# A change to a kernel

A Trainium2 kernel in raw Bass for eight cores. Each change is traced through the code before it is run; then its result is given, and at the end why.

## The inputs

From the reference program:

~~~python
kernel_name = 'mk_macaron_d1_jaxref_1024_bb3f45'
def setup_inputs(seed: int = 0):
    np.random.seed(seed)
    _w = jnp.asarray
    def _L0_attn_setup():
        import jax, jax.numpy as jnp
        import numpy as np
        B, S, E, H = (4, 4096, 1024, 16)
        D = E // H
        def _xavier(key, out_f, in_f):
            lim = float(np.sqrt(6.0 / (in_f + out_f)))
            return jax.random.uniform(key, (out_f, in_f), jnp.float32, -lim, lim)
        def _feature_map(t):
            return jax.nn.elu(t) + 1.0
        key = jax.random.key(seed)
        ks = jax.random.split(key, 9)
        x = jax.random.normal(ks[0], (B, S, E), jnp.float32)
        Wq = _xavier(ks[1], E, E)
        Wk = _xavier(ks[2], E, E)
        Wv = _xavier(ks[3], E, E)
        Wo = _xavier(ks[4], E, E)
        bq = jnp.zeros((E,), jnp.float32)
        bk = jnp.zeros((E,), jnp.float32)
        bv = jnp.zeros((E,), jnp.float32)
        bo = jnp.zeros((E,), jnp.float32)
        return {'x': x, 'Wq': Wq, 'bq': bq, 'Wk': Wk, 'bk': bk, 'Wv': Wv, 'bv': bv, 'Wo': Wo, 'bo': bo}
    _L0_attn_in = _L0_attn_setup()
    def _L0_ffn_setup():
        import jax, jax.numpy as jnp
        import numpy as np
        DIM = 1024
        MOE_HID = 512
        SHARED_HID = 2048
        N_EXPERTS = 16
        TOP_K = 2
        NORM_TOPK_PROB = True
        key = jax.random.key(seed)
        ks = jax.random.split(key, 9)
        s = 0.02
        x = jax.random.normal(ks[0], (2, 1024, DIM), dtype=jnp.float32)
        Wg = jax.random.normal(ks[1], (N_EXPERTS, DIM), dtype=jnp.float32) * s
        We_gate = jax.random.normal(ks[2], (N_EXPERTS, MOE_HID, DIM), dtype=jnp.float32) * s
        We_up = jax.random.normal(ks[3], (N_EXPERTS, MOE_HID, DIM), dtype=jnp.float32) * s
        We_down = jax.random.normal(ks[4], (N_EXPERTS, DIM, MOE_HID), dtype=jnp.float32) * s
        Ws_gate = jax.random.normal(ks[5], (SHARED_HID, DIM), dtype=jnp.float32) * s
        Ws_up = jax.random.normal(ks[6], (SHARED_HID, DIM), dtype=jnp.float32) * s
        Ws_down = jax.random.normal(ks[7], (DIM, SHARED_HID), dtype=jnp.float32) * s
        Wsg = jax.random.normal(ks[8], (1, DIM), dtype=jnp.float32) * s
        return {'x': x, 'Wg': Wg, 'We_gate': We_gate, 'We_up': We_up, 'We_down': We_down, 'Ws_gate': Ws_gate, 'Ws_up': Ws_up, 'Ws_down': Ws_down, 'Wsg': Wsg}
    _L0_ffn_in = _L0_ffn_setup()
    _d = {
        "L0_attn_x": _L0_attn_in["x"],
        "L0_attn_Wq": _L0_attn_in["Wq"],
        "L0_attn_bq": _L0_attn_in["bq"],
        "L0_attn_Wk": _L0_attn_in["Wk"],
        "L0_attn_bk": _L0_attn_in["bk"],
        "L0_attn_Wv": _L0_attn_in["Wv"],
        "L0_attn_bv": _L0_attn_in["bv"],
        "L0_attn_Wo": _L0_attn_in["Wo"],
        "L0_attn_bo": _L0_attn_in["bo"],
        "L0_ffn_Wg": _L0_ffn_in["Wg"],
        "L0_ffn_We_gate": _L0_ffn_in["We_gate"],
        "L0_ffn_We_up": _L0_ffn_in["We_up"],
        "L0_ffn_We_down": _L0_ffn_in["We_down"],
        "L0_ffn_Ws_gate": _L0_ffn_in["Ws_gate"],
        "L0_ffn_Ws_up": _L0_ffn_in["Ws_up"],
        "L0_ffn_Ws_down": _L0_ffn_in["Ws_down"],
        "L0_ffn_Wsg": _L0_ffn_in["Wsg"],
    }
    _x0 = _d["L0_attn_x"]
    _d["L0_attn_x"] = jax.random.normal(jax.random.fold_in(jax.random.key(seed), 1), (8, 2048, 1024), dtype=_x0.dtype)
    del _x0
    return _d
~~~

## The kernel

This version passes the check below. Parts that the changes do not touch are left out, as marked.

~~~python
import numpy as np
from contextlib import ExitStack
import concourse.bass as bass
import concourse.mybir as mybir
from concourse.bass_utils import run_bass_kernel_spmd
F32 = mybir.dt.float32
BF16 = mybir.dt.bfloat16
I32 = mybir.dt.int32
AF = mybir.ActivationFunctionType
ALU = mybir.AluOpType
AX = mybir.AxisListType
D = 1024
T = 2048
NTT = T // 128
NC = D // 128
NEXP = 16
HID = 512
SHID = 2048
NSTR = 3
NR = 47
PER = 16
SLOTS = NSTR * PER
LN_EPS = 1e-5
Z_EPS = 1e-6
FFN1, FFN2 = 0, 1
NYP = (4, 8)
LN_F1, LN_AT, LN_F2 = 0, 1, 2
LN_GROUPS = ([(0, 2), (2, 4), (4, 8), (8, 12), (12, 16)], [(t, t + 2) for t in range(0, 16, 2)],
             [(t, t + 4) for t in range(0, 16, 4)])
LN_G0 = (0, 5, 13)
SCRATCH = 4096
class Plan:
    def __init__(self, lead, tail):
# ... lines 34 to 41 left out
        self.S = {(u[1], u[2]): n for n, u in enumerate(self.units) if u[0] == "S"}
        self.R = {u[1]: n for n, u in enumerate(self.units) if u[0] == "R"}
        self.first = {self.S[7, b]: self.S[6, b] for b in range(4)} if len(tail) == 8 else {}
        self.G0, self.D0, self.A0, self.hslot, self.cons = [], [], [], [], []
        g = d = a = i = 0
        for n, u in enumerate(self.units):
# ... lines 48 to 56 left out
            elif n not in self.first.values():
                self.cons += [("add", a + o + 1) for o in range(8)]
                d += 8
                a += 8
        if len(tail) == 8:
            for n, u in enumerate(self.units):
                if u[0] == "S" and u[1] >= 6:
# ... lines 64 to 69 left out
P = [Plan("SSSS SSSS SS RRSRRSRRR SRSRRSRRSRRR SRSRRSRRSRRR SRRSRRRSRRRSRRRR SRRSRRRSRRRSRRRR",
# ... lines 71 to 73 left out
NU = len(P[0].units)
N_G = P[0].n_g
N_D = P[0].n_d
COMBINE = [
# ... lines 78 to 82 left out
SCALE = {(P[1].S[7, 1], 0): [0, 1], (P[1].S[7, 1], 1): [2, 3], (P[1].S[6, 2], 0): [4, 5], (P[1].S[6, 2], 1): [6, 7],
         (P[1].S[7, 2], 0): [8, 9], (P[1].S[7, 2], 1): [10], (P[1].S[6, 3], 0): [11], (P[1].S[6, 3], 1): [12, 13],
         (P[1].S[7, 3], 0): [14, 15]}
AUX = {
    FFN1: {(P[0].S[0, b], 0): [("lg", b)] for b in range(4)},
    FFN2: {(P[1].S[0, 0], 0): [("ln", 10)], (P[1].S[0, 0], 1): [("ln", 11)], (P[1].S[0, 0], 2): [("lg", 2)],
           **{(P[1].S[0, 1], j): [("ln", 12 + j)] for j in range(4)},
           (P[1].S[0, 2], 0): [("lg", 3)]},
}
for _b in range(3):
    for _j in range(4):
        AUX[FFN1].setdefault((P[0].S[0, _b], _j), []).append(("ln", 4 * _b + 4 + _j))
for _f in (FFN1, FFN2):
    AUX[_f][P[_f].S[1, 0], 3] = [("rank", 0)]
    AUX[_f][P[_f].S[1, 3], 1] = [("idx", 0)]
LG_UNIT = {FFN1: {P[0].S[0, b]: b for b in range(4)}, FFN2: {P[1].S[0, 0]: 2, P[1].S[0, 2]: 3}}
def build():
    nc = bass.Bass("TRN2", target_bir_lowering=False, dynamic_dma_scratch_size=SCRATCH)
    x_in = nc.dram_tensor("x_in", [T, D], F32, kind="ExternalInput")
    Wa = nc.dram_tensor("Wa", [4, 128, NC * D], F32, kind="ExternalInput")
    bq_c = nc.dram_tensor("bq_c", [128, NC], F32, kind="ExternalInput")
    b_r = nc.dram_tensor("b_r", [3, D], F32, kind="ExternalInput")
    wg_c = nc.dram_tensor("wg_c", [128, NC * 17], F32, kind="ExternalInput")
    We = [nc.dram_tensor(f"We{c}", [NEXP * 128, 4096], F32, kind="ExternalInput") for c in range(3)]
    Ws = nc.dram_tensor("Ws", [8 * 128, 6144], F32, kind="ExternalInput")
    out = nc.dram_tensor("out", [T, D], F32, kind="ExternalOutput")
    xnd = nc.dram_tensor("xnd", [T, D], BF16)
    ypair = nc.dram_tensor("ypair", [2 * T, D], F32)
    Wd = nc.dram_tensor("Wd", [NEXP * 128, 4096], BF16)
    with ExitStack() as ctx:
        top = [(nc.sbuf_base + 31) // 32 * 32]
        def sb(name, shape, dtype, at=None):
            n = int(np.prod(shape[1:])) * (2 if dtype == BF16 else 4)
            off = top[0] if at is None else at
            if at is None:
                top[0] = off + (n + 31) // 32 * 32
            return nc.alloc_sbuf_tensor_at(name, shape, dtype, offset=off)
        def sem(name):
            return ctx.enter_context(nc.semaphore(name))
        x_sb = sb("x_sb", [128, NTT, D], F32)
        xnT = sb("xnT", [128, NC, T], BF16)
        o_w3 = top[0]
        wst = [sb(f"wst{s}", [128, 3, 4096], BF16) for s in range(NSTR)]
        o_sl = top[0]
# ... lines 127 to 141 left out
        ones = sb("ones", [128, 128], BF16)
        wg = sb("wg", [128, NC, 17], BF16)
        tri = sb("tri", [128, 16, 16], BF16)
        c16 = sb("c16", [128, 16], F32)
        io48 = sb("io48", [128, 48], F32)
        io128 = sb("io128", [128, 128], BF16)
        tp1 = sb("tp1", [128, 16], F32)
        pcol = sb("pcol", [128, 1], F32)
        eps = sb("eps", [128, 1], F32)
        neg1 = sb("neg1", [128, 1], F32)
        bqs = sb("bqs", [128, NC], F32)
        wts = sb("wts", [128, 3, NTT], F32)
        thz = sb("thz", [128, NTT], F32)
        thd = sb("thd", [128, NTT], F32)
        dm = sb("dm", [128, NTT], F32)
        gat = sb("gat", [128, SLOTS], I32)
        sca = sb("sca", [128, SLOTS], I32)
        wli = sb("wli", [128, SLOTS], I32)
        bst = sb("bst", [128, 4, 12], F32)
        mv = sb("mv", [128, NTT, 2], F32)
        sd = sb("sd", [128, NTT], F32)
        rs = sb("rs", [128, NTT], F32)
        nb = sb("nb", [128, NTT], F32)
        den = sb("den", [128, 2, 16], F32)
        KVb = sb("KVb", [128, 8, 130], BF16)
        ksum = sb("ksum", [128, 8], F32)
        vadd = sb("vadd", [128, 8, 64], F32, o_sg)
        L17 = sb("L17", [128, NTT, 17], F32)
        o_w2 = o_w3 + 2 * 24576
        slab1 = sb("slab1", [128, 3, 2048], BF16, o_w2)
        hTx = sb("hTx", [128, 2, 2, 512], BF16, o_xg + 8192)
        xn = [sb(f"xn{j}", [128, D], BF16, o_y + 2048 * j) for j in range(8)]
        yp = [sb(f"yp{j}", [128, 2, D], F32, at) for j, at in enumerate(
            (o_xg, o_w2 + 16384, o_w3, o_w3 + 8192, o_w3 + 16384, o_w3 + 24576,
             o_w3 + 32768, o_w3 + 40960))]
        wo = sb("wo", [128, NC, D], BF16, o_w3)
        wq = sb("wq", [128, NC, D], BF16, o_w3 + 16384)
        wv = sb("wv", [128, NC, D], BF16, o_w3 + 32768)
        wk = sb("wk", [128, NC, D], BF16, o_w3 + 49152)
        bk2 = sb("bk2", [2, D], BF16, o_y + 8192)
        bvr = sb("bvr", [128, 16, 64], BF16, o_y + 10240)
        Vp = [sb(f"Vp{j}", [128, 16, 65], BF16, o_sl + 4096 + 2080 * j) for j in range(2)]
        Ks = sb("Ks", [128, 2, D], BF16, o_hts)
        ek = sb("ek", [128, 2, 512], BF16, o_sg)
        eq = sb("eq", [128, 2, 512], BF16, o_hts)
        rq = sb("rq", [128, 2, 512], BF16, o_hts + 2048)
        Ob = sb("Ob", [128, 16, 64], BF16, o_sg)
        QT = [sb("QT0", [128, NC, 512], BF16, o_xg), sb("QT1", [128, NC, 512], BF16, o_w2 + 16384)]
        OT = sb("OT", [128, 2, NC, 128], BF16, o_w2 + 12288)
        bor = sb("bor", [128, D], BF16, o_h)
        Aoh = sb("Aoh", [128, 32, 128], BF16, o_y)
        Bf = sb("Bf", [128, 32, 3, 48], BF16, o_y + 8192)
        gt1 = sb("gt1", [128, 16, 16], F32, o_y + 17408)
        gt2 = sb("gt2", [128, 16, 16], F32, o_y + 18432)
        cmp = sb("cmp", [128, 48, 16], BF16, o_y + 17408)
        oh1 = sb("oh1", [128, 16, 16], F32, o_y + 19456)
        oh2 = sb("oh2", [128, 16, 16], F32, o_y + 20480)
        M = sb("M", [128, 16, 16], BF16, o_y + 21504)
        ixs = sb("ixs", [128, 3, 48], F32, o_y + 22016)
        gv = sb("gv", [128, 4, 16], F32, o_y + 22592)
        gs = sb("gs", [128, 3, 32], F32, o_y + 22848)
        gj = sb("gj", [128, 3, 48], F32, o_y + 23232)
        pb = [ctx.enter_context(nc.psum_tensor(f"pb{i}", [128, 512], F32)) for i in range(8)]
        pT6 = pb[6][:, :].bitcast(BF16)
        pT7 = pb[7][:, :].bitcast(BF16)
        s_x = [sem(f"x_loaded{t}") for t in range(NTT)]
        s_c = sem("bq_loaded")
        s_wg = sem("wg_loaded")
        s_x1 = [sem(f"xn1_stored{j}") for j in range(8)]
        s_x2 = [sem(f"xn2_stored{j}") for j in range(6)]
        s_w = [[sem(f"w{s}{c}_loaded") for c in range(3)] for s in range(NSTR)]
        s_sl = [sem(f"slab_loaded{c}") for c in range(3)]
        s_sl1 = [sem(f"slab1_loaded{c}") for c in range(3)]
        s_ga = [sem(f"rows_gathered{j}") for j in range(4)]
        s_sc = [sem(f"y_scattered{j}") for j in range(3)]
        s_yp = [sem(f"ypair_loaded{j}") for j in range(8)]
        s_wa = [sem(f"attn_w_loaded{j}") for j in range(4)]
        s_bk = [sem("k_bias_loaded"), sem("v_bias_loaded")]
        s_bo = sem("o_bias_loaded")
        s_wd = [sem(f"down_w_copied{j}") for j in range(2)]
        s_out = [sem(f"out_stored{j}") for j in range(2)]
        p_set = sem("pool_consts")
        p_at = sem("attn_rows_set")
        p_xg = sem("rows_zeroed")
        p_bo = sem("o_bias_added")
        p_mx = sem("pair_summed")
        a_mx = sem("pair_scaled")
        e_ln = sem("xn_transposed")
        e_lg = sem("logits_done")
        e_rk = sem("ranks_done")
        e_ix = sem("slots_inverted")
        e_x = sem("rows_transposed")
        e_g = sem("gate_mm")
        e_u = sem("up_mm")
        e_h = sem("h_transposed")
        e_d = sem("down_mm")
        e_k = sem("k_mm")
        e_v = sem("v_mm")
        e_kv = sem("kv_mm")
        e_q = sem("q_mm")
        e_nm = sem("num_mm")
        e_ot = sem("o_transposed")
# ... lines 244 to 264 left out
        d_h = sem("h_done")
        d_ht = sem("hT_copied")
        d_ad = sem("x_plus_shared")
        d_c0 = sem("x_plus_first")
        d_cb = sem("x_plus_second")
        d_k = sem("k_features")
        d_kb = sem("kv_block_steps")
        d_ks = sem("k_sums")
        d_va = sem("v_bias_terms")
        d_q = sem("q_features")
        d_den = sem("den_steps")
        d_o = sem("o_scaled")
        d_at = sem("x_plus_attn")
        block = ctx.enter_context(nc.Block())
        NGATE = 50
        G_M, G_TH, G_WL, G_W, G_AB, G_IX = 12, 13, 25, 36, 43, 50
        CONSTS = 14
        def xcol(kc, t0, n):
            return xnT[:, kc, t0:t0 + n]
        def lg_ap(bank, b):
            return pb[bank][:, b * 68:(b + 1) * 68]
        def lg_bank(f, b):
            return (6, 0, 7, 7)[b] if f == FFN2 else 7
        def of_stream(j):
            return len(range(j, NR, NSTR))
        def sw(f, k):
            return 16 * (f * of_stream(k % NSTR) + k // NSTR + 1)
        def sl_count(f, g):
            return 16 * (f * 7 + (1 if g == 0 else g))
        def yp_count(f, t):
            return t // 4 + 1 if f == FFN1 else (4 if t % 8 < 4 else 0) + t // 8 + 1
        def slot(l, t):
            return t % (8, 4, 6)[l]
        def xnd_stored(e, f):
            for j, sm in enumerate((s_x1, s_x2)[f]):
                e.wait_ge(sm, 16 * len(range(j, NTT, (8, 6)[f])))
        def ln_bank(i):
            return pb[2 + i][:, :].bitcast(BF16) if i < 4 else pT6
        def ln_group(l, t):
            return [b for b, g in enumerate(LN_GROUPS[l]) if g[0] <= t < g[1]][0]
        def slab_of(f, g):
            return slab1 if g == 1 or (f == FFN2 and g == 7) else slab
        def hid(f, n, hc):
            j = P[f].hslot[n]
            return hTs[:, j, hc, :] if j < 2 else hTx[:, j - 2, hc, :]
        @block.tensor
        def _(e):
            def ln_tile(l, t):
                i = l * NTT + t
                e.wait_ge(a_xn, i + 1)
                if i > 4:
                    e.wait_ge(a_ln, i)
                pt = ln_bank(i)
                for kc in range(NC):
                    m = e.transpose(pt[:, kc * 128:(kc + 1) * 128], xn[slot(l, t)][:, kc * 128:(kc + 1) * 128],
                                    ident[:, :])
                m.then_inc(e_ln, 1)
            def logits(f, b):
                l = LN_F1 if f == FFN1 else LN_F2
                e.wait_ge(a_ln, l * NTT + 4 * b + 4)
                e.wait_ge(d_lc, f * 4 + b)
                bank = lg_bank(f, b)
                for t in range(4 * b, 4 * b + 4):
                    for kc in range(NC):
                        m = e.matmul(pb[bank][:, t * 17:(t + 1) * 17], xcol(kc, t * 128, 128), wg[:, kc, :],
                                     start=(kc == 0), stop=(kc == NC - 1))
                m.then_inc(e_lg, 1)
            def rank(f):
                e.wait_ge(d_g, f * NGATE + G_M)
                e.wait_ge(d_lc, f * 4 + 4)
                e.matmul(pb[7][:, 0:256], upper[:, :], M[:, :, :].rearrange("p t e -> p (t e)"),
                         start=True, stop=False, skip_group_check=True)
                for t in range(NTT):
                    m = e.matmul(pb[7][:, (t + 1) * 16:272], ones[:, :],
                                 bass.AP(M, t * 16, [[256, 128], [0, NTT - t], [1, 16]]),
                                 start=False, stop=(t == NTT - 1), skip_group_check=True)
                m.then_inc(e_rk, 1)
            def invert(f):
                e.wait_ge(d_g, f * NGATE + G_AB)
                for kt in range(32):
                    n = 96 if kt < 16 else 144
                    m = e.matmul(pb[7][:, 0:n], Aoh[:, kt, :],
                                 Bf[:, kt, :, :].rearrange("p a j -> p (a j)")[:, 0:n],
                                 start=(kt == 0), stop=(kt == 31), skip_group_check=True)
                m.then_inc(e_ix, 1)
            def aux(f, n, j):
                for kind, a in AUX[f].get((n, j), []):
                    if kind == "ln":
                        ln_tile(LN_F1 if f == FFN1 else LN_F2, a)
                    elif kind == "lg":
                        logits(f, a)
                    elif kind == "rank":
                        rank(f)
                    else:
                        invert(f)
            def rows_T(f, n):
                for k in P[f].rows.get(n, []):
                    if k == 0:
                        e.wait_ge(a_ln, (NTT if f == FFN1 else 3 * NTT))
                    e.wait_ge(a_xt, f * NR + k)
                    e.wait_ge(s_ga[k % 3], 16 * (f * of_stream(k % 3) + k // 3 + 1))
                    for kc in range(NC):
                        m = e.transpose(pT6[:, kc * 128:(kc + 1) * 128], xg[k % 3][:, kc * 128:(kc + 1) * 128],
                                        ident[:, :])
                    m.then_inc(e_x, 1)
            def h_T(f, n):
                if n and P[f].units[n - 1][0] == "R":
                    k = P[f].units[n - 1][1]
                    e.wait_ge(d_h, f * N_G + P[f].G0[n - 1] + 1)
                    e.wait_ge(d_ht, f * NR + k)
                    if k == 0:
                        e.wait_ge(d_g, f * NGATE + 44)
                    for kc in range(4):
                        m = e.transpose(pT7[:, kc * 128:(kc + 1) * 128], h_r[:, kc * 128:(kc + 1) * 128],
                                        ident[:, :])
                    m.then_inc(e_h, 1)
            def down_s(f, n, o0, o1):
                if n < 0 or P[f].units[n][0] != "S" or n in P[f].first.values():
                    return
                parts = [P[f].first[n], n] if n in P[f].first else [n]
                e.wait_ge(d_h, f * N_G + P[f].G0[n] + 2)
# ... lines 386 to 399 left out
            def down_r(f, n):
                if n < 0 or P[f].units[n][0] != "R":
                    return
                a = P[f].units[n][1]
                e.wait_ge(d_ht, f * NR + a + 1)
# ... lines 405 to 413 left out
            def slab_in(f, g, c):
                if g == 1:
                    e.wait_ge(s_sl1[c], 16 * (f + 1))
                elif f == FFN2 and g == 7:
                    e.wait_ge(s_sl1[c], 48)
                else:
                    e.wait_ge(s_sl[c], sl_count(f, g))
            def drained(f, q):
                if q >= 4:
                    who, cnt = P[f].cons[q - 4]
                    if who == "add":
                        e.wait_ge(d_ad, f * 256 + cnt)
                    else:
                        e.wait_ge(a_y, f * 2 * NR + cnt)
            def ffn(f):
                l = LN_F1 if f == FFN1 else LN_F2
                for n, (kind, a, b) in enumerate(P[f].units):
                    i = f * N_G + P[f].G0[n]
# ... lines 432 to 482 left out
            for t in range(4):
                ln_tile(LN_F1, t)
            ffn(FFN1)
            ln_tile(LN_AT, 0)
# ... lines 487 to 489 left out
            def kv(t):
                e.wait_ge(d_k, 2 * t + 2)
                e.wait_ge(a_v, 2 * t + 2)
                for pr in range(8):
                    bank = (4, 5, 7)[pr // 3]
                    c0 = (pr % 3) * 130
                    m = e.matmul(pb[bank][:, c0:c0 + 130], Ks[:, t % 2, pr * 128:(pr + 1) * 128],
                                 Vp[t % 2][:, 2 * pr:2 * pr + 2, :].rearrange("p a b -> p (a b)"),
                                 start=(t == 0 and pr % 3 == 0), stop=(t == NTT - 1), skip_group_check=True)
                m.then_inc(e_kv, 1)
# ... lines 500 to 529 left out
            def q_mm(i):
                blk, qc = divmod(i, NC)
                if i == 0:
                    e.wait_ge(s_wa[2], 16)
                    e.wait_ge(d_k, 2 * NTT)
                    e.wait_ge(a_ek, 2 * NTT)
                if i >= 2:
                    e.wait_ge(a_rq, i - 1)
                for kc in range(NC):
                    m = e.matmul(pb[i % 2][:, :], wq[:, kc, qc * 128:(qc + 1) * 128], xcol(kc, blk * 512, 512),
                                 start=(kc == 0), stop=(kc == NC - 1))
                m.then_inc(e_q, 1)
            def num(t):
                blk = t // 4
                e.wait_ge(d_kb, 13)
                e.wait_ge(d_q, 8 * blk + 8)
                if t:
                    e.wait_ge(d_o, 3 * t)
                for pr in range(8):
                    bank = 2 + pr // 3
                    c0 = (pr % 3) * 130
                    m = e.matmul(pb[bank][:, c0:c0 + 130], QT[blk % 2][:, pr, (t % 4) * 128:(t % 4) * 128 + 128],
                                 KVb[:, pr, :], start=True, stop=True)
                m.then_inc(e_nm, 1)
            def out_T(t):
                e.wait_ge(d_o, 3 * t + 3)
                if t:
                    e.wait_ge(a_ot, t)
                of = Ob[:, :, :].rearrange("p h c -> p (h c)")
                for kc in range(NC):
                    m = e.transpose(pT6[:, kc * 128:(kc + 1) * 128], of[:, kc * 128:(kc + 1) * 128], ident[:, :])
                m.then_inc(e_ot, 1)
            def proj(t):
                e.wait_ge(a_ot, t + 1)
                if t == 0:
                    e.wait_ge(s_wa[3], 16)
                for n in range(2):
                    if t:
                        e.wait_ge(d_at, 2 * t - 1 + n)
                    bank = (5, 7)[n]
                    for kc in range(NC):
                        m = e.matmul(pb[bank][:, :], OT[:, t % 2, kc, :], wo[:, kc, n * 512:(n + 1) * 512],
                                     start=(kc == 0), stop=(kc == NC - 1))
                    m.then_inc(e_wo, 1)
            for i in range(NC):
                q_mm(i)
            for t in range(NTT):
                num(t)
                if t in (10, 14):
                    e.wait_ge(a_ot, t)
                    logits(FFN2, (t - 10) // 4)
                if t < 12:
                    q_mm(8 + 2 * t)
                    q_mm(9 + 2 * t)
                if t >= 6:
                    e.wait_ge(a_ot, t)
                    if t == 10:
                        e.wait_ge(d_lc, 5)
                    ln_tile(LN_F2, t - 6)
                if t:
                    proj(t - 1)
                if t >= 6:
                    e.wait_ge(a_ln, 2 * NTT + t - 5)
                out_T(t)
            proj(NTT - 1)
            e.wait_ge(d_at, 2 * NTT)
            e.wait_ge(d_o, 3 * NTT)
            e.wait_ge(a_rq, 32)
            e.wait_ge(d_lc, 6)
            ffn(FFN2)
            down_s(FFN2, NU - 1, 0, 8)
        @block.scalar
        def _(e):
            def std(l, b):
                s = slice(*LN_GROUPS[l][b])
                e.wait_ge(d_mv, l * NTT + s.stop)
                e.activation(sd[:, s], mv[:, s, 1], AF.Sqrt,
                             bias=eps[:, :]).then_inc(a_sq, 1)
            def norm(l, t):
                i = l * NTT + t
                e.wait_ge(d_rs, LN_G0[l] + ln_group(l, t) + 1)
                if l == LN_F1 and t >= 8:
                    e.wait_ge(e_ln, i - 7)
                    e.wait_ge(s_x1[t % 8], 16)
                if l == LN_AT:
                    e.wait_ge(e_ln, i - 3)
                if l == LN_F2:
                    e.wait_ge(e_ln, i - 5 if t >= 6 else 2 * NTT)
                    if t >= 6:
                        e.wait_ge(s_x2[t % 6], 16 * (t // 6))
                e.activation(xn[slot(l, t)][:, :], x_sb[:, t, :], AF.Identity, bias=nb[:, t:t + 1],
                             scale=rs[:, t:t + 1]).then_inc(a_xn, 1)
            def ln_copy(l, t):
                i = l * NTT + t
                e.wait_ge(e_ln, i + 1)
                e.activation(xnT[:, :, t * 128:(t + 1) * 128], ln_bank(i).rearrange("p (c t) -> p c t", t=128),
                             AF.Copy).then_inc(a_ln, 1)
            def tanh_z(f, b):
                e.wait_ge(d_lc, f * 4 + b + 1)
                e.activation(thz[:, 4 * b:4 * b + 4], L17[:, 4 * b:4 * b + 4, 16], AF.Tanh,
                             scale=0.5).then_inc(a_tz, 1)
            def tanh_d(f):
                e.wait_ge(d_g, f * NGATE + G_TH)
                e.activation(thd[:, :], dm[:, :], AF.Tanh, scale=0.5).then_inc(a_td, 1)
            def aux(f, n, j):
                for kind, a in AUX[f].get((n, j), []):
                    if kind == "ln":
                        ln_copy(LN_F1 if f == FFN1 else LN_F2, a)
            def silu(i):
                e.wait_ge(e_g, i + 1)
                if i >= 2:
                    e.wait_ge(d_h, i - 1)
                e.activation(sg[:, i % 2, :], pb[0][:, :], AF.Silu).then_inc(a_sg, 1)
            def y_copy(f, n):
                if n >= 0 and P[f].units[n][0] == "R":
                    k = P[f].units[n][1]
                    if k >= 3:
                        e.wait_ge(s_sc[k % 3], 16 * (f * of_stream(k % 3) + k // 3))
                    for o in range(2):
                        q = P[f].D0[n] + o
                        e.wait_ge(e_d, f * N_D + q + 1)
                        e.activation(y[k % 3][:, o * 512:(o + 1) * 512], pb[2 + q % 4][:, :],
                                     AF.Copy).then_inc(a_y, 1)
            def scale_pairs(f, n, hc):
                for t in SCALE.get((n, hc), []) if f == FFN2 else []:
                    e.wait_ge(s_yp[t % NYP[f]], 32 * yp_count(f, t))
                    e.wait_ge(d_g, f * NGATE + G_W)
                    for k in range(2):
                        e.activation(yp[t % NYP[f]][:, k, :], yp[t % NYP[f]][:, k, :], AF.Copy,
                                     scale=wts[:, k, t:t + 1]).then_inc(a_mx, 1)
            def ffn(f):
                for n, (kind, a, b) in enumerate(P[f].units):
# ... lines 662 to 665 left out
                    if first and b < 3:
                        norm(LN_F1, 4 * b + 6)
                    if kind == "S":
                        aux(f, n, 1)
                        if first and b < 3:
                            norm(LN_F1, 4 * b + 7)
                        y_copy(f, n - 1)
                        scale_pairs(f, n, 0)
# ... lines 674 to 681 left out
                    if first and b < 2:
                        std(LN_F1, b + 3)
                        norm(LN_F1, 4 * b + 8)
                        norm(LN_F1, 4 * b + 9)
                    if f == FFN2 and kind == "S" and a == 0 and b == 0:
                        for t in range(12, 16):
                            norm(LN_F2, t)
                    for k in P[f].rows.get(n, []):
                        e.wait_ge(e_x, f * NR + k + 1)
# ... lines 691 to 699 left out
            for b in range(2):
                std(LN_F1, b)
                for t in (2 * b, 2 * b + 1):
                    norm(LN_F1, t)
                for t in (2 * b, 2 * b + 1):
                    ln_copy(LN_F1, t)
            std(LN_F1, 2)
            norm(LN_F1, 4)
            norm(LN_F1, 5)
            ffn(FFN1)
            ln_copy(LN_AT, 0)
            e.wait_ge(p_at, 3)
            for t in range(NTT):
                for n in range(2):
# ... lines 714 to 717 left out
                    else:
                        e.wait_ge(d_h, N_G)
                    e.activation(ek[:, n, :], pb[n][:, :], AF.Exp, bias=neg1[:, :]).then_inc(a_ek, 1)
                for n in range(2):
                    e.wait_ge(e_v, 2 * t + n + 1)
# ... lines 723 to 732 left out
            def q_act(i):
                if i >= 2:
                    e.wait_ge(d_q, i - 1)
                else:
                    e.wait_ge(e_kv, NTT)
                qc = i % NC
                e.wait_ge(e_q, i + 1)
                e.wait_ge(s_c, 16)
                e.activation(eq[:, i % 2, :], pb[i % 2][:, :], AF.Exp, bias=bqs[:, qc:qc + 1]).then_inc(a_eq, 1)
                e.activation(rq[:, i % 2, :], pb[i % 2][:, :], AF.Relu, bias=bqs[:, qc:qc + 1]).then_inc(a_rq, 1)
            for i in range(NC):
                q_act(i)
            for t in range(NTT):
# ... lines 746 to 748 left out
                if t >= 5:
                    norm(LN_F2, t - 5)
                if t >= 6:
                    ln_copy(LN_F2, t - 6)
                e.wait_ge(e_ot, t + 1)
                if t >= 2:
                    e.wait_ge(e_wo, 2 * (t - 1))
                e.activation(OT[:, t % 2, :, :].rearrange("p c t -> p (c t)"), pT6, AF.Copy).then_inc(a_ot, 1)
                if t in (10, 14):
                    tanh_z(FFN2, (t - 10) // 4)
                if t % 4 == 0 and t:
                    std(LN_F2, t // 4 - 1)
            norm(LN_F2, 11)
            std(LN_F2, 3)
            ffn(FFN2)
            y_copy(FFN2, NU - 1)
        @block.vector
        def _(e):
            def stats(l, t):
                i = l * NTT + t
                if l == LN_F1:
                    e.wait_ge(s_x[t], 16)
                if l == LN_AT:
                    e.wait_ge(d_cb, t + 1)
                if l == LN_F2:
                    e.wait_ge(d_at, 2 * t + 2)
                if i >= 4:
                    e.wait_ge(d_mv, i - 3)
                for c in range(2):
                    e.bn_stats(bst[:, t % 4, 6 * c:6 * c + 6], x_sb[:, t, c * 512:(c + 1) * 512]).then_inc(d_st, 1)
                e.wait_ge(d_st, 2 * i + 2)
                if l and t == 0:
                    e.wait_ge(a_sq, LN_G0[l])
                e.bn_aggr(mv[:, t, :], bst[:, t % 4, :]).then_inc(d_mv, 1)
            def scales(l, b):
                i = LN_G0[l] + b
                s = slice(*LN_GROUPS[l][b])
                e.wait_ge(a_sq, i + 1)
                if l:
                    e.wait_ge(a_xn, l * NTT)
                e.reciprocal(rs[:, s], sd[:, s]).then_inc(d_rc, 1)
                e.wait_ge(d_rc, i + 1)
                e.scalar_tensor_tensor(nb[:, s], mv[:, s, 0], -1.0, rs[:, s], op0=ALU.mult, op1=ALU.mult
                                       ).then_inc(d_rs, 1)
            def logits_copy(f, b):
                e.wait_ge(e_lg, f * 4 + b + 1)
                if f:
                    e.wait_ge(d_g, NGATE)
                    e.wait_ge(a_tz, 4)
                e.tensor_copy(L17[:, 4 * b:4 * b + 4, :].rearrange("p t e -> p (t e)"),
                              lg_ap(lg_bank(f, b), b)).then_inc(d_lc, 1)
            def sig(f, b):
                e.wait_ge(a_tz, f * 4 + b + 1)
                if f:
                    e.wait_ge(d_ad, 256)
                e.tensor_scalar(wts[:, 2, 4 * b:4 * b + 4], thz[:, 4 * b:4 * b + 4], 0.25, 0.25,
                                op0=ALU.mult, op1=ALU.add).then_inc(d_sig, 1)
# ... lines 806 to 808 left out
            def over_e(j):
                return bass.AP(gv, j * 16, [[64, 128], [1, 16], [0, 16]])
            def top_first(f):
                g = f * NGATE
# ... lines 813 to 844 left out
            sl, tl, rr = gs[:, 0, :], gs[:, 1, :], gs[:, 2, :]
            ej, wf, sm = gj[:, 0, :], gj[:, 1, :], gj[:, 2, :]
            e3, w3, m3 = [gj[:, j, :].rearrange("p (s i) -> p s i", i=16) for j in range(3)]
            BIG = 12582912.0
# ... lines 849 to 908 left out
            def tile_hot(f):
                g = f * NGATE
                e.wait_ge(d_g, g + 33)
                xnd_stored(e, f)
                e.tensor_tensor(Bf[:, :, 2, :], bass.AP(io48, 0, [[48, 128], [0, 32], [1, 48]]),
                                bass.AP(gs, 32, [[96, 128], [1, 32], [0, 48]]), op=ALU.is_equal).then_inc(d_g, 1)
            def tile_fields(f):
                g = f * NGATE
                e.wait_ge(d_g, g + 37)
                for k in range(2):
                    op = e.tensor_tensor(Bf[:, 16 * k:16 * k + 16, 0, :], Bf[:, 16 * k:16 * k + 16, 2, :],
                                         bass.AP(tp1, 0, [[16, 128], [1, 16], [0, 48]]), op=ALU.mult)
                op.then_inc(d_g, 1)
                e.tensor_scalar(Bf[:, :, 1, :], Bf[:, :, 2, :], pcol[:, :], None, op0=ALU.mult).then_inc(d_g, 1)
            def row_hot(f, q):
                g = f * NGATE
                e.wait_ge(d_g, g + 34)
                xnd_stored(e, f)
                e.tensor_tensor(Aoh[:, 8 * q:8 * q + 8, :], bass.AP(io128, 0, [[128, 128], [0, 8], [1, 128]]),
                                bass.AP(gs, 64 + 8 * q, [[96, 128], [1, 8], [0, 128]]), op=ALU.is_equal
                                ).then_inc(d_g, 1)
# ... lines 930 to 975 left out
            def tail_point(f, n, p):
                for t in COMBINE[f].get((n, p), []):
                    combine(f, t)
                    if f == FFN1:
                        stats(LN_AT, t)
                    if f == FFN1 and t == 1:
                        scales(LN_AT, 0)
            def add_shared(f, n, o0, o1):
                if n < 0 or P[f].units[n][0] != "S" or n in P[f].first.values():
                    return
                kind, a, b = P[f].units[n]
                if o0 == 0:
# ... lines 988 to 998 left out
                for o in range(o0, o1):
                    t = 4 * b + o // 2
                    q = P[f].D0[n] + o
                    xs = x_sb[:, t, (o % 2) * 512:(o % 2) * 512 + 512]
                    e.wait_ge(e_d, f * N_D + q + 1)
                    e.scalar_tensor_tensor(xs, pb[2 + q % 4][:, :], wts[:, 2, t:t + 1], xs,
                                           op0=ALU.mult, op1=ALU.add).then_inc(d_ad, 1)
                added[f][b] = f * 256 + P[f].A0[n] + o1
            def combine(f, t):
                i = f * NTT + t
                if f == FFN2:
                    e.wait_ge(p_mx, t + 1)
                    e.wait_ge(d_ad, added[f][t // 4])
                    e.tensor_tensor(x_sb[:, t, :], x_sb[:, t, :], yp[t % NYP[f]][:, 0, :], op=ALU.add).then_inc(d_cb, 1)
                    mixed[f] = i + 1
                    return
                e.wait_ge(s_yp[t % NYP[f]], 32 * yp_count(f, t))
                e.wait_ge(d_ad, added[f][t // 4])
                e.wait_ge(d_g, f * NGATE + G_W)
                e.scalar_tensor_tensor(x_sb[:, t, :], yp[t % NYP[f]][:, 0, :], wts[:, 0, t:t + 1], x_sb[:, t, :],
                                       op0=ALU.mult, op1=ALU.add).then_inc(d_c0, 1)
                e.wait_ge(d_c0, i + 1)
                e.scalar_tensor_tensor(x_sb[:, t, :], yp[t % NYP[f]][:, 1, :], wts[:, 1, t:t + 1], x_sb[:, t, :],
                                       op0=ALU.mult, op1=ALU.add).then_inc(d_cb, 1)
                mixed[f] = i + 1
            def hT_copy(f, n):
                if n >= 0 and P[f].units[n][0] == "R":
                    k = P[f].units[n][1]
                    e.wait_ge(e_h, f * NR + k + 1)
                    e.tensor_copy(hT_r[:, :, :].rearrange("p c t -> p (c t)"), pT7[:, 0:512]).then_inc(d_ht, 1)
            def hidden(f, n, hc):
                i = f * N_G + P[f].G0[n]
                e.wait_ge(a_sg, i + hc + 1)
                e.wait_ge(e_u, i + hc + 1)
                dst = hid(f, n, hc) if P[f].units[n][0] == "S" else h_r[:, :]
                e.tensor_tensor(dst, sg[:, (i + hc) % 2, :], pb[1][:, :], op=ALU.mult).then_inc(d_h, 1)
            def ffn(f):
                for n, (kind, a, b) in enumerate(P[f].units):
# ... lines 1037 to 1043 left out
                    add_shared(f, n - 1, 0, 2)
                    if n in LG_UNIT[f] and not (f == FFN2 and LG_UNIT[f][n] == 2):
                        logits_copy(f, LG_UNIT[f][n])
                    hidden(f, n, 0)
                    if f == FFN1 and a == 0 and b < 2:
                        stats(LN_F1, 4 * b + 8)
                        stats(LN_F1, 4 * b + 9)
                    gate_point(f, n, 1)
                    add_shared(f, n - 1, 2, 4)
                    gate_point(f, n, 2)
                    tail_point(f, n, 2)
                    add_shared(f, n - 1, 4, 6)
                    if n in LG_UNIT[f] and f == FFN2 and LG_UNIT[f][n] == 2:
                        logits_copy(f, LG_UNIT[f][n])
                    hidden(f, n, 1)
# ... lines 1059 to 1062 left out
                    if f == FFN1 and a == 0 and b < 2:
                        stats(LN_F1, 4 * b + 10)
                        stats(LN_F1, 4 * b + 11)
                        scales(LN_F1, b + 3)
                    gate_point(f, n, 4)
                    tail_point(f, n, 4)
                add_shared(f, NU - 1, 0, 8)
            for b in range(3):
                for t in range(*LN_GROUPS[LN_F1][b]):
                    stats(LN_F1, t)
                scales(LN_F1, b)
            ffn(FFN1)
            for t in range(NTT):
# ... lines 1076 to 1092 left out
            def q_feat(i):
                blk, qc = divmod(i, NC)
                e.wait_ge(a_rq, i + 1)
                if blk >= 2:
                    e.wait_ge(e_nm, 4 * (blk - 1))
                if blk < 2 and qc == 0:
                    e.wait_ge(d_cb, NTT)
                e.scalar_tensor_tensor(QT[blk % 2][:, qc, :], eq[:, i % 2, :], 1.0, rq[:, i % 2, :],
                                       op0=ALU.min, op1=ALU.add).then_inc(d_q, 1)
# ... lines 1102 to 1125 left out
            for t in range(NTT):
# ... lines 1127 to 1142 left out
                if t in (10, 14):
                    logits_copy(FFN2, (t - 10) // 4)
                if t < 12:
                    q_feat(8 + 2 * t)
                    q_feat(9 + 2 * t)
                if t:
                    for n in range(2):
                        xs = x_sb[:, t - 1, n * 512:(n + 1) * 512]
                        e.wait_ge(p_bo, t)
                        e.wait_ge(e_wo, 2 * (t - 1) + n + 1)
                        e.tensor_tensor(xs, xs, pb[(5, 7)[n]][:, :], op=ALU.add).then_inc(d_at, 1)
                    stats(LN_F2, t - 1)
                if t % 4 == 0 and t:
                    scales(LN_F2, t // 4 - 1)
                if t in (10, 14):
                    sig(FFN2, (t - 10) // 4)
            for n in range(2):
                xs = x_sb[:, NTT - 1, n * 512:(n + 1) * 512]
                e.wait_ge(p_bo, NTT)
                e.wait_ge(e_wo, 2 * (NTT - 1) + n + 1)
                e.tensor_tensor(xs, xs, pb[(5, 7)[n]][:, :], op=ALU.add).then_inc(d_at, 1)
            stats(LN_F2, NTT - 1)
            scales(LN_F2, 3)
            ffn(FFN2)
        @block.gpsimd
        def _(e):
# ... lines 1169 to 1171 left out
            def shared(dst, sems, g, c):
                e.dma_start(dst[:, c, :], Ws[g * 128:(g + 1) * 128, c * 2048:(c + 1) * 2048]).then_inc(sems[c], 16)
# ... lines 1174 to 1208 left out
            def weights(f, k, c):
                s, i = k % NSTR, k // NSTR
                j = s * PER + i
                if f == FFN2 and k == 1 and c == 2:
                    for h in range(2):
                        e.wait_ge(s_wd[h], 8 * NEXP)
                e.indirect_dma_start(
                    out=wst[s][:, c, :], out_offset=None, in_=(Wd if f == FFN2 and c == 2 else We[c])[:, :],
                    in_offset=bass.IndirectOffsetOnAxis(ap=wli[:, j:j + 1], axis=0),
                    bounds_check=r_w, oob_is_err=False).then_inc(s_w[s][c], 16)
            def gather(f, k):
                j = (k % NSTR) * PER + k // NSTR
                if k >= 3:
                    e.wait_ge(e_x, f * NR + k - 2)
                e.indirect_dma_start(
                    out=xg[k % 3][:, :], out_offset=None, in_=xnd[:, :],
                    in_offset=bass.IndirectOffsetOnAxis(ap=gat[:, j:j + 1], axis=0),
                    bounds_check=r_x, oob_is_err=False).then_inc(s_ga[k % 3], 16)
            def scatter(f, k):
                j = (k % NSTR) * PER + k // NSTR
                e.wait_ge(a_y, f * 2 * NR + 2 * k + 2)
                e.indirect_dma_start(
                    out=ypair[:, :], out_offset=bass.IndirectOffsetOnAxis(ap=sca[:, j:j + 1], axis=0),
                    in_=y[k % 3][:, :], in_offset=None,
                    bounds_check=r_y, oob_is_err=False).then_inc(s_sc[k % 3], 16)
            def next_shared(f, n, c):
                if n < 0 or P[f].units[n][0] != "S" or P[f].units[n][2] != 3 or P[f].units[n][1] in ((1, 7), (1, 6, 7))[f]:
                    return
                g = P[f].units[n][1]
                if c == 2:
                    e.wait_ge(e_d, f * N_D + P[f].D0[n] + 8)
                else:
                    e.wait_ge((e_g, e_u)[c], f * N_G + P[f].G0[n] + 2)
                shared(slab, s_sl, 2 if g == 0 else g + 1, c)
            def ffn(f):
                for n, (kind, a, b) in enumerate(P[f].units):
                    i = f * N_G + P[f].G0[n]
                    if n > 1 and P[f].units[n - 2][0] == "R":
                        scatter(f, P[f].units[n - 2][1])
                    next_shared(f, n, 0)
                    next_shared(f, n, 1)
                    next_shared(f, n - 1, 2)
                    if kind == "S" and a == 1 and b == 1:
                        e.wait_ge(d_g, f * NGATE + G_WL)
                        for c in range(3):
                            weights(f, 1, c)
                    if kind == "S" and a == 1 and b == 3:
                        e.wait_ge(d_g, f * NGATE + G_IX)
                        for j in range(3):
                            e.memset(xg[j][:, :], 0.0).then_inc(p_xg, 1)
                        e.wait_ge(p_xg, 3 * (f + 1))
                        for k in range(3):
                            gather(f, k)
                    if kind == "S" and a == 2 and b == 0:
                        e.wait_ge(e_d, f * N_D + P[f].D0[P[f].S[1, 3]] + 8)
                        for c in range(3):
                            weights(f, 2, c)
                    if kind == "R":
                        if a == 0:
                            gather(f, 3)
                        if a + 4 < NR:
                            gather(f, a + 4)
                        if a + NSTR < NR:
                            e.wait_ge(e_g, i + 1)
                            weights(f, a + NSTR, 0)
                            e.wait_ge(e_u, i + 1)
                            weights(f, a + NSTR, 1)
                    if n and P[f].units[n - 1][0] == "R":
                        k = P[f].units[n - 1][1]
                        e.wait_ge(e_d, f * N_D + P[f].D0[n - 1] + 2)
                        if k + NSTR < NR:
                            weights(f, k + NSTR, 2)
                        if f == FFN2 and k == NR - 1:
                            for c in range(3):
                                shared(slab1, s_sl1, 7, c)
            def attn_w(dst, j):
                e.dma_start(dst[:, :, :].rearrange("p c o -> p (c o)"), Wa[j, :, :]).then_inc(s_wa[j], 16)
            def bias_rows():
                e.wait_ge(s_sc[2], 16 * of_stream(2))
                e.memset(bk2[:, :], 1.0).then_inc(p_at, 1)
                e.wait_ge(p_at, 1)
                e.dma_start(bk2[0:1, :], b_r[0:1, :]).then_inc(s_bk[0], 16)
                e.dma_start(bvr[:, :, :].rearrange("p h c -> p (h c)"), bass.AP(b_r, D, [[0, 128], [1, D]])).then_inc(s_bk[1], 16)
            def v_ones():
                e.wait_ge(e_d, N_D)
                for j in range(2):
                    e.memset(Vp[j][:, :, 64:65], 1.0).then_inc(p_at, 1)
                e.dma_start(bor[:, :], bass.AP(b_r, 2 * D, [[0, 128], [1, D]])).then_inc(s_bo, 16)
            def add_o_bias(t):
                e.wait_ge(a_xn, NTT + t + 1)
                e.tensor_tensor(x_sb[:, t, :], x_sb[:, t, :], bor[:, :], op=ALU.add).then_inc(p_bo, 1)
            def copy_down(i):
                if i >= 2:
                    e.wait_ge(s_wd[i % 2], 16 * (i // 2))
                e.dma_start(Wd[i * 128:(i + 1) * 128, :], We[2][i * 128:(i + 1) * 128, :]).then_inc(s_wd[i % 2], 16)
# ... lines 1304 to 1309 left out
            attn_w(wq, 2)
            e.wait_ge(s_bo, 16)
            for t in range(12):
                add_o_bias(t)
            e.wait_ge(d_cb, NTT)
            attn_w(wo, 3)
            for t in range(12, NTT):
                add_o_bias(t)
            for i in range(3):
                copy_down(i)
            e.wait_ge(e_kv, NTT)
            for c in range(3):
                shared(slab, s_sl, 0, c)
            for c in range(3):
                shared(slab1, s_sl1, 1, c)
            for i in range(3, NEXP):
                copy_down(i)
            e.wait_ge(e_wo, 2 * NTT)
            for c in range(3):
                e.dma_start(wst[0][:, c, :], We[c][0:128, :]).then_inc(s_w[0][c], 16)
            ffn(FFN2)
            for t in range(NTT):
                pair = yp[t % NYP[FFN2]]
                e.wait_ge(a_mx, 2 * t + 2)
                e.tensor_tensor(pair[:, 0, :], pair[:, 0, :], pair[:, 1, :], op=ALU.add).then_inc(p_mx, 1)
            for j in range(3):
                e.wait_ge(s_sc[j], 32 * of_stream(j))
        @block.sync
        def _(e):
            e.dma_start(bqs[:, :], bq_c[:, :]).then_inc(s_c, 16)
            def store_xn(l, t):
                e.wait_ge(a_xn, l * NTT + t + 1)
                e.dma_start(xnd[t * 128:(t + 1) * 128, :], xn[slot(l, t)][:, :]).then_inc((s_x1 if l == LN_F1 else s_x2)[slot(l, t)], 16)
            def load_pair(f, t):
                if t == 0:
                    for j in range(3):
                        e.wait_ge(s_sc[j], 16 * of_stream(j) * (f + 1))
                if f == FFN1 and t == 4:
                    e.wait_ge(s_wa[1], 16)
                if t >= NYP[f]:
                    e.wait_ge(d_cb, f * NTT + t - NYP[f] + 1)
                for k in range(2):
                    e.dma_start(yp[t % NYP[f]][:, k, :], ypair[k * T + t * 128:k * T + (t + 1) * 128, :]
                                ).then_inc(s_yp[t % NYP[f]], 16)
            for t in range(NTT):
                e.dma_start(x_sb[:, t, :], x_in[t * 128:(t + 1) * 128, :]).then_inc(s_x[t], 16)
            for t in range(NTT):
                store_xn(LN_F1, t)
            for t in range(NTT):
                load_pair(FFN1, t)
            for t in range(NTT):
                store_xn(LN_F2, t)
            def store_out(b):
                for t in range(4 * b, 4 * b + 4):
                    e.wait_ge(d_cb, NTT + t + 1)
                    e.wait_ge(d_ad, 256 + P[FFN2].A0[P[FFN2].S[7, b]] + 2 * (t % 4) + 2)
                    e.dma_start(out[t * 128:(t + 1) * 128, :], x_sb[:, t, :]).then_inc(s_out[t % 2], 16)
            for t in range(12):
                load_pair(FFN2, t)
            store_out(0)
            for t in range(12, 16):
                load_pair(FFN2, t)
            for b in range(1, 4):
                store_out(b)
            for j in range(2):
                e.wait_ge(s_out[j], 16 * 8)
    return nc
def _stage(inputs):
    f = np.float32
    def arr(k):
        return np.asarray(inputs[k], dtype=f)
    def rows(w):
        o, d = w.shape
        return w.T.reshape(d // 128, 128, o).transpose(1, 0, 2).reshape(128, -1)
    c = np.ascontiguousarray
    Wa = c(np.stack([rows(arr(f"L0_attn_W{n}")) for n in ("k", "v", "q", "o")], 0))
# ... lines 1386 to 1398 left out
    for core in range(8):
        m = dict(shared)
        m["x_in"] = c(x[core])
        in_maps.append(m)
    return in_maps
def kernel(**inputs):
    in_maps = _stage(inputs)
    nc = build()
    res = run_bass_kernel_spmd(nc, in_maps, core_ids=list(range(8)))
    out = np.stack([np.asarray(r["out"]) for r in res.results], axis=0)
    return np.ascontiguousarray(out.astype(np.float32))
~~~

## The check

Each version is built for the chip and then run in the instruction-level simulator with its race detector on. The run must end, and the outputs must be finite and agree with the reference within bounds. A version can fail by a data race, a semaphore race, a deadlock, NaN or inf, wrong values, a read of memory that it has not written, or a refusal by the build. The simulator fills memory that was never written with NaN and refuses most reads of bytes that still belong to an earlier tile.

## Change 1, to the kernel above

~~~diff
--- before.py
+++ after.py
@@ -171,6 +171,7 @@
         slab1 = sb("slab1", [128, 3, 2048], BF16, o_w2)
         hTx = sb("hTx", [128, 2, 2, 512], BF16, o_xg + 8192)
         xn = [sb(f"xn{j}", [128, D], BF16, o_y + 2048 * j) for j in range(8)]
+        xn2 = xn[:6] + [sb(f"xn2{j}", [128, D], BF16, o_w3 + 32768 + 2048 * j) for j in range(8)]
         yp = [sb(f"yp{j}", [128, 2, D], F32, at) for j, at in enumerate(
             (o_xg, o_w2 + 16384, o_w3, o_w3 + 8192, o_w3 + 16384, o_w3 + 24576,
              o_w3 + 32768, o_w3 + 40960))]
@@ -208,7 +209,7 @@
         s_c = sem("bq_loaded")
         s_wg = sem("wg_loaded")
         s_x1 = [sem(f"xn1_stored{j}") for j in range(8)]
-        s_x2 = [sem(f"xn2_stored{j}") for j in range(6)]
+        s_x2 = [sem(f"xn2_stored{j}") for j in range(14)]
         s_w = [[sem(f"w{s}{c}_loaded") for c in range(3)] for s in range(NSTR)]
         s_sl = [sem(f"slab_loaded{c}") for c in range(3)]
         s_sl1 = [sem(f"slab1_loaded{c}") for c in range(3)]
@@ -294,10 +295,12 @@
         def yp_count(f, t):
             return t // 4 + 1 if f == FFN1 else (4 if t % 8 < 4 else 0) + t // 8 + 1
         def slot(l, t):
-            return t % (8, 4, 6)[l]
+            return t % (8, 4, 14)[l]
+        def row_buf(l, t):
+            return (xn2 if l == LN_F2 else xn)[slot(l, t)]
         def xnd_stored(e, f):
             for j, sm in enumerate((s_x1, s_x2)[f]):
-                e.wait_ge(sm, 16 * len(range(j, NTT, (8, 6)[f])))
+                e.wait_ge(sm, 16 * len(range(j, NTT, (8, 14)[f])))
         def ln_bank(i):
             return pb[2 + i][:, :].bitcast(BF16) if i < 4 else pT6
         def ln_group(l, t):
@@ -316,7 +319,7 @@
                     e.wait_ge(a_ln, i)
                 pt = ln_bank(i)
                 for kc in range(NC):
-                    m = e.transpose(pt[:, kc * 128:(kc + 1) * 128], xn[slot(l, t)][:, kc * 128:(kc + 1) * 128],
+                    m = e.transpose(pt[:, kc * 128:(kc + 1) * 128], row_buf(l, t)[:, kc * 128:(kc + 1) * 128],
                                     ident[:, :])
                 m.then_inc(e_ln, 1)
             def logits(f, b):
@@ -614,10 +617,11 @@
                 if l == LN_AT:
                     e.wait_ge(e_ln, i - 3)
                 if l == LN_F2:
-                    e.wait_ge(e_ln, i - 5 if t >= 6 else 2 * NTT)
-                    if t >= 6:
-                        e.wait_ge(s_x2[t % 6], 16 * (t // 6))
-                e.activation(xn[slot(l, t)][:, :], x_sb[:, t, :], AF.Identity, bias=nb[:, t:t + 1],
+                    e.wait_ge(e_ln, 2 * NTT)
+                    if t >= 14:
+                        e.wait_ge(e_ln, i - 13)
+                        e.wait_ge(s_x2[t - 14], 16)
+                e.activation(row_buf(l, t)[:, :], x_sb[:, t, :], AF.Identity, bias=nb[:, t:t + 1],
                              scale=rs[:, t:t + 1]).then_inc(a_xn, 1)
             def ln_copy(l, t):
                 i = l * NTT + t
@@ -1339,7 +1343,7 @@
             e.dma_start(bqs[:, :], bq_c[:, :]).then_inc(s_c, 16)
             def store_xn(l, t):
                 e.wait_ge(a_xn, l * NTT + t + 1)
-                e.dma_start(xnd[t * 128:(t + 1) * 128, :], xn[slot(l, t)][:, :]).then_inc((s_x1 if l == LN_F1 else s_x2)[slot(l, t)], 16)
+                e.dma_start(xnd[t * 128:(t + 1) * 128, :], row_buf(l, t)[:, :]).then_inc((s_x1 if l == LN_F1 else s_x2)[slot(l, t)], 16)
             def load_pair(f, t):
                 if t == 0:
                     for j in range(3):
~~~

### Trace

1. The hunks, in order.
 - `xn2` is a new list: `xn[:6]` plus eight [128, 1024] BF16 tensors at `o_w3 + 32768 + 2048 * j`.
 - `s_x2` grows from 6 to 14 semaphores.
 - `slot` takes LN_F2 modulo 14. `row_buf` picks `xn2` for LN_F2 and `xn` otherwise. `xnd_stored` uses a stride of 14.
 - `ln_tile` (TensorE) reads `row_buf`.
 - `norm` (ScalarE) drops the LN_F2 reuse waits for t = 6..13, keeps them for t = 14 and 15, and writes `row_buf`.
 - `store_xn` (sync queue) reads `row_buf` and increments `s_x2[slot]`.

2. Slots and counts. For LN_F2, t = 0..13 use slots 0..13, and t = 14, 15 reuse slots 0, 1. `xnd_stored` for FFN2 gives `range(0,16,14)` = 2 stores (32), slot 1 also 32, and slots 2..13 one store each (16). `store_xn` produces exactly those counts. For t = 14, `norm` waits for `e_ln` at 46 - 13 = 33, which is the transpose of LN_F2 tile 0, and for `s_x2[0]` at 16, its store. For t = 15 the values are 34 and `s_x2[1]` at 16. The second store into each semaphore is issued only after the matching `a_xn`, so one increment at a time is in flight. The counts hold.

3. LN_F1 and LN_AT. `row_buf` falls to `xn[t % 8]` and `xn[t % 4]`, as in the passing code, and `s_x1` is untouched. The operands of the ACTIVATE, the transpose and the DMA are SBUF BF16 rows on 128 partitions, as before. Eight extra semaphores on the printed count (73 through `s_out`, then a few dozen engine ones) stay under the 256 on the core, of which some are reserved. No SBUF is added, since the addresses are explicit.

4. What lives at the new bytes? Slots 6..13 cover `o_w3 + 32768` to `o_w3 + 49152`. `wv` sits at exactly that range (8 * 1024 * 2 = 16384 bytes). `wst[1]` starts at `o_w3 + 24576`, with planes of 8192 bytes: c = 0 at 24576, c = 1 at 32768, c = 2 at 40960. So slots 6..9 are plane 1 of `wst[1]`, and slots 10..13 are plane 2. `yp[6]` and `yp[7]` are at 32768 and 40960.

5. Can `norm` write slot 6 while `wv` is still read? Tile 6 is normalized in the ScalarE loop at t = 11 through `norm(LN_F2, t - 5)`. Earlier in that stream `q_act(0)` waits `e.wait_ge(e_kv, NTT)`. The sixteenth `kv` matmul waits `a_v` at 32, so it comes after every value matmul that reads `wv`. Closed by that `e_kv` wait.

6. Do `yp[6]`, `yp[7]` or `wst[0]` collide? FFN1 uses only pairs 0..3, none in the range. FFN2's `load_pair` first waits all scatters of FFN2, which lie beyond the gate work of all 16 tiles. The early refill `wst[0]` ends at `o_w3 + 24576`. `slab1` begins at `o_w3 + 49152`, right where slot 13 ends. `OT` and `QT1` lie higher. No overlap in time or space there.

7. The removed ScalarE waits: does anything else lean on `e_ln, i - 5` for t = 6..13? PSUM bank 6 is protected on TensorE by `if i > 4: e.wait_ge(a_ln, i)`. `nb` and `rs` are covered by the `d_rs` wait. ScalarE can only run further ahead into distinct buffers, and `ln_tile` still waits `a_xn, i + 1`. No cycle appears, because waits were only taken away, and the two new ones at t = 14, 15 need stores and transposes of tiles 0, 1, done in the attention loop.

8. Next user of `wst[1]`: the gpsimd FFN2 loop, unit S(1,1), has `e.wait_ge(d_g, f * NGATE + G_WL)`, that is 50 + 25 = 75, then `weights(f, 1, c)` for c = 0, 1, 2. The indirect DMA with c = 1 writes slots 6..9, and c = 2 writes slots 10..13. Are all readers of those slots ordered before it?

9. TensorE readers: the transposes of tiles 6..13 end with `e_ln`, ScalarE copies them out (`a_ln`), and `logits(FFN2, b)` waits `a_ln` at `2*NTT + 4*b + 4`. The gate values come from those logits, so `d_g` 75 would follow the transposes if it consumes all blocks. `top_first` is partly left out, but the routing needs every logit. This reader closes through `e_lg` and `d_lc`.

10. DMA readers: `store_xn(LN_F2, t)` for t = 6..13 reads slots 6..13 and signals only `s_x2[6..13]`. Who waits on those? In `norm`, only `s_x2[t - 14]`, so indices 0 and 1. Otherwise only `xnd_stored`, whose printed calls are in `tile_hot` and `row_hot`. `tile_hot` first waits `d_g` at g + 33, and `row_hot` at g + 34. Both calls therefore stand after the increments numbered up to 33 were already made, so number 25 is reached earlier. The vector engine's wait on the stores does not precede `G_WL`.

11. Does the gpsimd stream get the order elsewhere before S(1,1)? Its `e_wo` wait at 32, `next_shared`'s `e_g`, `e_u` and `e_d` waits, and `s_wd` in `weights` for c = 2 all concern matmuls or the `Wd` copies. None descends from a store's completion. `G_IX`, behind `xnd_stored`, is waited only at S(1,3), later in the same stream. The `s_x2[0]`, `s_x2[1]` waits in `norm` prove only stores 0 and 1. The Trainium skill's DMA page says that DMAs are not ordered by sharing engines and that a completion semaphore is the ordering an author has, so here issuing store 6 before store 14, for which nothing waits ahead of increment 25, or before the weight gather proves nothing.

12. Was this order needed before? The old LN_F2 slots were all in `o_y`, first overwritten by `Aoh` and `Bf`, and the two `xnd_stored` calls guard exactly those. `wst[1]` held no row buffer, so `G_WL` sufficed. The move creates a new pair: the sync-queue read of slots 6..13 against the gpsimd indirect write into planes 1 and 2 of `wst[1]`. `gate_point` and `weight_rows` are left out in part; no printed line puts a wait for stores 6 to 13 ahead of increment 25.

13. Weighing: counts, legality, earlier users and the transposes hold. The unordered pair is store tile 6..13 against `weights(FFN2, 1, 1)` and `(FFN2, 1, 2)`. In time the stores very likely finish long before, so values would stay right, but nothing orders the two and the race detector should report it. The forecast is a data race in SBUF.

Verdict before the run: it fails with a data race (chance of passing: 6 in 100).

### Result

The version failed with a data race.

~~~text
RaceCondition: Single-core race (core 0)
WRITE(wst1_46) without proper synchronization with prior op READ(xn20_100) that updates xn2_stored6 to 16, but this WRITE only waited on xn2_stored6 >= 0. Both are SDMA packets (numbered per (queue, engine) ring, over the whole run, in the order their producers registered them): prior is packets on HWDGE queue of SP (qSPDynamicHW) engines 0,1,2,3,4,5,6,7,8,9,10,11,12,13,14,15 (#71 on engine 0); current is packets on SWDGE queue 0 (qPoolDynamic) engines 0,1,2,3,4,5,6,7,8,9,10,11,12,13,14,15 (#296 on engine 0): different DMA queues, and nothing but a waited semaphore orders packets across queues [cut]
Prior Instruction I-18009 :  SP DMACopy out=[dt.bfloat16@xnd_set+786432:[[1024, 128], [1, 1024]]] in=[dt.bfloat16@xn20_100_set:[[1024, 128], [1, 1024]]] queue=qSPDynamicHW mode=Copy oob_is_err=True cce_op=AluOpType.bypass single_packet=False ant_dge_precooked=True  update:S[xn2_stored6]+=16
Current Instruction I-17370 :  PL DMACopy out=[dt.bfloat16@wst1_46_set+4096:[[12288, 128], [1, 4096]]] in=[dt.float32@We1_set:[[4096, 2048], [1, 4096]], dt.int32@wli_79_set+16:[[48, 128], [1, 1]], R[Pool_val_2047_16735]] queue=qPoolDynamic mode=Copy oob_is_err=False cce_op=AluOpType.bypass single_packet=False ant_dge_precooked=False  update:S[w11_loaded]+=16
~~~

## Trying a fix

Step 10 found this: `xnd_set+786432` is row 768, the store of tile 6; `wst1_46_set+4096` with `w11_loaded` is `weights(FFN2, 1, 1)`, which waited for 0. The Pool queue must wait for `s_x2[6]` to `s_x2[13]` before both overlapping gathers, the c = 2 one included.

~~~diff
--- before.py
+++ after.py
@@ -1255,4 +1255,7 @@
                     if kind == "S" and a == 1 and b == 1:
                         e.wait_ge(d_g, f * NGATE + G_WL)
+                        if f == FFN2:
+                            for j in range(6, 14):
+                                e.wait_ge(s_x2[j], 16)
                         for c in range(3):
                             weights(f, 1, c)
~~~

Each of `s_x2[6]` to `s_x2[13]` receives exactly one 16, so the new waits cover all eight stores before planes 1 and 2 are rewritten. These stores precede the FFN2 pair loads on the sync queue and need nothing that Pool does later, so no cycle should form. Later writers of these bytes follow the same Pool waits through scatters. The remaining risk is a reader or writer in left-out lines that the first race hid. Chance of passing: 92 in 100.

The patched version passed the check.

The run confirms that the loop orders all eight stores before the gathers into `wst[1]`, and no second fault showed; the patched version was not run on a chip. The patch cures the fault and keeps the 14 slots. It also holds the c = 0 gather, which needs none of these waits, since plane 0 ends at `o_w3 + 32768`, where slot 6 begins. The try's "through scatters" fits the FFN2 pair loads but not the later weight gathers into `wst[1]`: these follow the new waits by the order of the Pool stream itself.

## Why change 1 failed

The deciding rule is in the Trainium skill's DMA page: the order that a kernel author has between DMAs on different queues is a waited completion semaphore, waited for directly or through a chain of waits. Here the store is on the sync queue and the gather on the Pool queue. In the passing kernel the LN_F2 rows stayed in `o_y`, whose overwriting by `Aoh` and `Bf` is guarded by the `xnd_stored` calls. A chip could, without the order, store weight bytes into `xnd`; that was not run.

The trace in hindsight. The forecast was right, by the true cause. Steps 10 and 11 decided it.

Step 7 is false in "the two new ones at t = 14, 15": the passing `norm` already waited there, for `e_ln` 41 and 42 and for `s_x2[2]` and `s_x2[3]` at 32; the change altered the targets.

Step 11 is too wide in "None descends from a store's completion". The `e_g` and `e_u` waits of `next_shared` at unit S(0,3) follow the normalizing of tiles 14 and 15, which waited for stores 0 and 1. The step's next lines grant those two stores, and stores 6 to 13 stay unordered.

Step 9 (`top_first`) and step 12 (`gate_point`, `weight_rows`) rested partly on left-out lines. The result settles step 12's doubt for the reported pair: no unseen line orders the store of tile 6. Step 13's "very likely finish long before" is a guess, not run.

To carry over. When a row buffer moves into memory that a later DMA refills, check that the refill is ordered after the completion of every DMA on another queue that reads the buffer, by its own wait on the completion semaphore or by a wait that follows from one; the waits that guarded the old place may come too late for the new one.
